# A change to a kernel

A Trainium2 kernel in raw Bass. Each change is traced through the code before it is run; then its result is given, and at the end why.

## The inputs

From the reference program:

~~~python
kernel_name = 'mk_gnn_ffn_d2_gnn_r32_4585e9'
~~~

The reference program's inputs, by name, type and shape:

~~~text
x: float32 [3125, 256]
src: int32 [50000]
dst: int32 [50000]
edge_weight: float32 [50000]
L0_gnn_weight: float32 [256, 256]
L0_gnn_bias: float32 [256]
L0_ffn_sW1: float32 [256, 256]
L0_ffn_sb1: float32 [256]
L0_ffn_sW2: float32 [256, 128]
L0_ffn_sb2: float32 [128]
L0_ffn_sW3: float32 [128, 256]
L0_ffn_sb3: float32 [256]
L0_ffn_eW1: float32 [4, 256, 128]
L0_ffn_eb1: float32 [4, 128]
L0_ffn_eW2: float32 [4, 128, 64]
L0_ffn_eb2: float32 [4, 64]
L0_ffn_eW3: float32 [4, 64, 256]
L0_ffn_eb3: float32 [4, 256]
L0_ffn_gW: float32 [256, 4]
L0_ffn_gb: float32 [4]
L1_gnn_weight: float32 [4, 256, 64]
L1_gnn_att_src: float32 [1, 4, 64]
L1_gnn_att_dst: float32 [1, 4, 64]
L1_gnn_bias: float32 [256]
L1_ffn_router_w: float32 [32, 256]
L1_ffn_router_b: float32 [32]
L1_ffn_W1: float32 [32, 256, 64]
L1_ffn_b1: float32 [32, 64]
L1_ffn_W2: float32 [32, 64, 256]
L1_ffn_b2: float32 [32, 256]
~~~

## The kernel

This version passes the check below. Parts that the changes do not touch are left out, as marked.

~~~python
from contextlib import ExitStack
import concourse.bass as bass
from concourse import mybir
ALU = mybir.AluOpType
ACT = mybir.ActivationFunctionType
AX = mybir.AxisListType
F32 = mybir.dt.float32
BF16 = mybir.dt.bfloat16
I32 = mybir.dt.int32
LEVEL = 99
D = 256
NB = 25
BN = 125
N = NB * BN
EP = 125
EC = 400
E = EP * EC
SUB = 4
G = 128 * SUB
LOG_G = G.bit_length() - 1
IPH = 2
T = SUB * IPH
NI = -(-((E + NB * (G - 1)) // G) // (2 * IPH)) * 2 * IPH
PACK = 32
NH = NI // IPH
SC = 8
NSC = EC // SC
H = 4
# ... lines 29 to 31 left out
S1 = H * C1 + H
SA = H * C1
CH = 5
CT = CH * BN
NC = NB // CH
# ... lines 37 to 43 left out
BIG = 2.0 ** 100
# ... lines 45 to 52 left out
        self.start, self.base, self.n = start, start, 0
# ... lines 54 to 58 left out
        self.base, self.n = self.start + turn * per, 0
# ... lines 60 to 62 left out
        self.base, self.n = self.start, 0
# ... lines 64 to 77 left out
def gnn_moe_kernel(nc, x, src, dst, edge_weight, g0_w, g0_b, sW1, sb1, sW2, sb2, sW3, sb3, eW1, eb1, eW2, eb2,
                   eW3, eb3, gW, gb, g1_w, g1_as, g1_ad, g1_b, r_w, r_b, W1, b1, W2, b2, out):
    buckets = [nc.dram_tensor("edges_by_dst", [E + G, 4], F32, kind="Internal").ap(),
               nc.dram_tensor("edges_by_src", [E + G, 2], F32, kind="Internal").ap()]
# ... lines 82 to 84 left out
    with ctx:
        def sb(name, shape, dt=F32):
            return ctx.enter_context(nc.sbuf_tensor(name, shape, dt))
# ... lines 88 to 92 left out
        x_rows = sb("x_rows", [BN, NB, D])
        rows = sb("rows", [BN, NB, S1])
        acc_all = sb("acc_all", [128, NB * SA])
        tmp_all = sb("tmp_all", [128, NB * D])
        acc, tmp = acc_all[0:BN, :], tmp_all[0:BN, :]
        acc3 = acc.rearrange("p (b f) -> p b f", f=SA)
        tmp3 = tmp.rearrange("p (b f) -> p b f", f=D)
        W1_s = acc_all[:, 0:2 * 2048].rearrange("p (k n) -> p k n", k=2)
        W2_s = tmp_all[:, 0:16 * D].rearrange("p (m n) -> p m n", n=D)
        X = rows[:, :, 0:D]
        X0 = acc3[:, :, 0:D]
        parts0 = [acc[:, i * NB * SP // 2:(i + 1) * NB * SP // 2].bitcast(BF16) for i in range(2)]
        parts0.append(tmp[:, 0:NB * SP // 2].bitcast(BF16))
        iota_row = sb("iota_row", [128, BN])
        ident = sb("ident", [128, 128])
        ident_b = sb("ident_b", [128, 128], BF16)
        before = sb("before", [EP, EP], BF16)
# ... lines 110 to 113 left out
        pad = sb("pad", [128, SUB, 4])
# ... lines 115 to 122 left out
        marks = sb("marks", [128, 20])
        blk_i = [sb(f"blk_i{i}", [128, NB], I32) for i in range(2)]
        item_base = [sb(f"item_base{i}", [128, NI]) for i in range(2)]
        item_pair = [sb(f"item_pair{i}", [128, NH], I32) for i in range(2)]
        item_first = [sb(f"item_first{i}", [128, NI], I32) for i in range(2)]
        item_f = sb("item_f", [128, NI])
# ... lines 129 to 134 stand in the diff
        work = sb("work", [128, WORK])
        at = [0]
        def cut(n, parts=128, dt=F32):
            v = work[0:parts, at[0]:at[0] + n]
            at[0] += n
            assert at[0] <= WORK, at[0]
            return v if dt is F32 else v.bitcast(dt)
# ... lines 142 to 145 left out
        ge = rows[0:EP, :, :].rearrange("p b f -> p (b f)")[:, 0:(NB + 1) * EC // 2].bitcast(BF16)
        ge = ge.rearrange("p (h t) -> p h t", t=EC)
        hot = acc[0:EP, 0:NB * EC // 2].bitcast(BF16)
        hot3 = hot.rearrange("p (h t) -> p h t", t=EC)
        at[0] = 0
        far0 = [cut(T * SP).rearrange("p (j f) -> p j f", f=SP) for _ in range(3)]
        hot_w = cut(T * BN).rearrange("p (j n) -> p j n", n=BN)
        hot_e0 = [cut(T * BN // 2, 128, BF16).rearrange("p (j n) -> p j n", n=BN) for _ in range(3)]
        hot_n0 = [cut(T * 64, BN, BF16) for _ in range(3)]
        ebuf0 = [cut(T * 4) for _ in range(3)]
        local0 = [cut(T) for _ in range(3)]
        es = [cut(T) for _ in range(16)]
        nd = [cut(T) for _ in range(3)]
        gram = [cut(T) for _ in range(3)]
        at[0] = 0
        far1 = [cut(T * S1).rearrange("p (j f) -> p j f", f=S1) for _ in range(3)]
        hot_e = [cut(T * BN).rearrange("p (j n) -> p j n", n=BN) for _ in range(3)]
        hot_n = [cut(T * 64, BN, BF16) for _ in range(3)]
# ... lines 164 to 170 stand in the diff
        adT = cut(T * 64, 3 * H, BF16)
        tile_max = [cut(T * H, BN).rearrange("p (j h) -> p j h", h=H) for _ in range(3)]
        half_max = [cut(IPH * H, BN).rearrange("p (k h) -> p k h", h=H) for _ in range(6)]
        mn_rest = [cut(IPH * H, BN).rearrange("p (k h) -> p k h", h=H) for _ in range(2)]
        keep = [cut(IPH * H, BN).rearrange("p (k h) -> p k h", h=H) for _ in range(3)]
        a_parts = cut(NB * H * 3 // 2, BN, BF16)
        a_rest = cut(NB * H, BN)
        node_e = cut(IPH * H * 3, BN, BF16).rearrange("p (k h s) -> p k h s", h=2 * H, s=3)
        at[0] = 0
        stage = cut(CH * D, BN)
        stage3 = stage.rearrange("p (b f) -> p b f", f=D)
        xT = cut(2 * CT).rearrange("p (k n) -> p k n", k=2)
        PN = PARTS[0][1] * BN
        route = [cut(CH * 32, BN).rearrange("p (b e) -> p b e", e=32) for _ in range(6)]
        r1 = [cut(CH, BN) for _ in range(3)]
# ... lines 186 to 197 left out
        sc = [sb(f"sc{i}", [BN, NB]) for i in range(16)]
# ... lines 199 to 208 left out
        g1_att = sb("g1_att", [128, 2, 256])
        g1_s = sb("g1_s", [128, 2, SA + 2 * H])
        g1_b_s = sb("g1_b_s", [128, 256])
        rw_n, rw_T, rb_s = tmp_all[0:32, 0:D], sb("rw_T", [128, 2, 32]), sb("rb_s", [128, 32])
# ... lines 213 to 219 stand in the diff
                 "dense_left acc_free tmp_free mm_act read_act mm_dve read_dve logit_mm gates_ready gates_turned gT_ready out_ready out_stored").split()
        S = {n: sem(n) for n in names}
        block = ctx.enter_context(nc.Block())
        def wide(v, n):
            return v.unsqueeze(2).to_broadcast([v.shape[0], v.shape[1], n])
        @block.sync
        def _(sp):
            def load(to, of, signal):
                sp.dma_start(to, of, allow_slow_non_contiguous=True).then_inc(S[signal], 16)
            def row(v, parts):
                return v.unsqueeze(0).to_broadcast([parts, v.shape[0]])
# ... lines 231 to 233 left out
            load(x_rows[:, :, :], x.rearrange("(b p) f -> p b f", p=BN), "x_loaded")
# ... lines 235 to 237 left out
            load(buckets[0][E:E + G, :].rearrange("(p j) w -> p j w", j=SUB), pad[:, :, :], "pads_written")
            load(buckets[1][E:E + G, :].rearrange("(p j) w -> p j w", j=SUB), pad[:, :, 0:2], "pads_written")
# ... lines 240 to 249 left out
            load(sb2_s[:, :], sb2.unsqueeze(1), "w1_loaded")
# ... lines 251 to 260 left out
            def scatter_staging(which):
                wid = (4, 2)[which]
# ... lines 263 to 283 left out
            def item_loads(which, bufs, name, used):
                wid = (4, 2)[which]
                bucketed(which)
                sem_name, per = used
                def load_slot(n, slot, free=None):
# ... lines 289 to 292 left out
                    for k in range(IPH):
                        sp.dma_start(bufs[slot][:, k * SUB * wid:(k + 1) * SUB * wid],
                                     buckets[which][bass.ds(firsts[k], G), :].rearrange("(p j) w -> p (j w)", j=SUB))\
                          .then_inc(S[f"{name}_{slot}"], 16)
# ... lines 297 to 326 left out
            if LEVEL < 99:
# ... lines 328 to 330 left out
                sp.wait_ge(S["table0_written"], 16)
        @block.gpsimd
        def _(pool):
# ... lines 334 to 366 left out
            def scatter(which):
                wid = (4, 2)[which]
# ... lines 369 to 377 left out
            def gather(which, table, width, bufs, to, names, sums_base):
                wid = (4, 2)[which]
                pool.wait_ge(S[f"table{which}_written"], 16)
                def slot_rows(slot, landed, free=None):
                    pool.wait_ge(S[f"{names[0]}_{slot}"], landed)
# ... lines 383 to 385 left out
                    for j in range(T):
                        pool.indirect_dma_start(
                            out=to[slot][:, j, 0:width], out_offset=None, in_=table,
                            in_offset=bass.IndirectOffsetOnAxis(ap=bufs[slot].bitcast(I32)[:, j * wid:j * wid + 1], axis=0))\
                            .then_inc(S[f"{names[1]}_{slot}"], 16)
# ... lines 391 to 405 left out
        def _(pe):
# ... lines 407 to 427 left out
            def turn0(n, slot):
                pe.wait_ge(S["hot_e_ready"], n + 1)
# ... lines 430 to 434 left out
            def turn(n, par):
                pe.wait_ge(S["hot_e_ready"], n + 1 + NH)
                pe.wait_ge(S["hot_n_ready"], n + 1 + NH)
# ... lines 438 to 440 left out
            def sums1(n, slot, k):
                pe.wait_ge(S["msg_ready"], n * 2 + k + 1)
                pe.wait_ge(S["sum_read"], n * 2 + k + 2 * NH + 1)
# ... lines 444 to 520 left out
            def turn_chunk(i, base):
                pe.wait_ge(S["stage_ready"], i + 1 + base)
# ... lines 523 to 529 left out
                mm.then_inc(S["stage_turned"], 1)
# ... lines 531 to 627 left out
            rows_flat = rows[:, :, :].rearrange("p b f -> p (b f)")
            if LEVEL >= 2:
                pe.wait_ge(S["parts_ready"], 1)
# ... lines 631 to 636 left out
            if LEVEL >= 3:
                with pe.Fori(0, NC) as i:
                    project(i, 0, 0, g0_T, D)
            if LEVEL >= 4:
                pe.wait_ge(S["w1_loaded"], 16 * W1_LOADS)
                with pe.Fori(0, NC) as i:
                    experts0(i)
            if LEVEL >= 5:
                pe.wait_ge(S["w_turn"], 2)
                with pe.Fori(0, NC) as i:
                    project(i, 2 * NC, 9 * NC + NC * CH, g1_s, SA + 2 * H)
            if LEVEL >= 6:
# ... lines 649 to 654 left out
                for k in range(IPH):
                    sums1(NH - 1, (NH - 1) % 3, k)
            if LEVEL >= 7:
                pe.wait_ge(S["w4_loaded"], 48)
                with pe.Fori(0, NC) as i:
                    experts1(i)
        @block.scalar
        def _(act):
            asked = Count()
            def serve(*calls):
                act.wait_ge(S["ask"], asked.next())
                for c in calls[:-1]:
                    c()
                calls[-1]().then_inc(S["answer"], 1)
            def copy(to, of):
                return act.activation(to, of, ACT.Copy)
            act.wait_ge(S["w_turned"], 1)
# ... lines 672 to 680 stand in the diff
            serve(lambda: act.activation(ball2[:, 3:4], ball2[:, 1:2], ACT.Tanh))
            def hot_copies0(n, slot):
                act.wait_ge(S["turned"], n + 1)
                copy(hot_n0[slot], bank[0][:, :].bitcast(BF16)[0:BN, :]).then_inc(S["hot_n_ready"], 1)
            def hot_copies(n, par):
                act.wait_ge(S["turned"], n + 1 + NH)
                for q in range(2):
                    last = copy(hot_n[par][:, q * 512:(q + 1) * 512], bank[q][0:BN, :])
                last.then_inc(S["hot_n_ready"], 1)
                for q in range(2):
                    last = act.activation(pen[par][:, q * 512:(q + 1) * 512], bank[q][0:BN, :], ACT.Copy, scale=BIG, bias=-BIG)
                last.then_inc(S["pen_ready"], 1)
# ... lines 693 to 696 left out
            def edges0(n, slot, lap, left):
                if left >= 2:
                    hot_copies0(n + 2, (slot + 2) % 3)
                if left >= 1:
                    near_norms(n + 1, (slot + 1) % 3, range(5, T))
                serve(lambda: act.activation(es[15], es[14], ACT.Ln))
                if left >= 2:
                    near_norms(n + 2, (slot + 2) % 3, range(5))
            def edges1(n, slot, lap, left):
                serve(lambda: act.activation(keep[slot], half_max[5], ACT.Exp))
                serve(lambda: act.activation(ad[3], ad[3], ACT.Exp))
                if left >= 1:
                    ad_copy(n + 1)
                if left >= 2:
# ... lines 711 to 714 left out
            def xT_copies(i, base):
                act.wait_ge(S["stage_turned"], i + 1 + base + 1)
                for p, (b0, nb) in enumerate(PARTS):
                    last = copy(xT[:, 0, b0 * BN:(b0 + nb) * BN], bank[p][:, 0:nb * BN])
                last.then_inc(S["xT_act"], 1)
# ... lines 720 to 722 left out
            def experts0(i):
                xT_copies(i, NC)
                serve(lambda: act.activation(route[3][:, :, 0:4], route[3][:, :, 0:4], ACT.Exp))
                serve(lambda: act.activation(route[5][:, :, 0:4], route[5][:, :, 0:4], ACT.Exp))
# ... lines 727 to 752 left out
            if LEVEL >= 3:
                serve(lambda: act.activation(tmp3, X, ACT.Square))
                serve(lambda: act.activation(sc[5][:, :], sc[5][:, :], ACT.Tanh))
                serve(lambda: act.activation(tmp3, X, ACT.Square))
                with act.Fori(0, NC) as i:
                    xT_copies(i, 0)
                serve(lambda: act.activation(tmp3, X, ACT.Square))
                serve(lambda: act.activation(sc[11][:, :], sc[11][:, :], ACT.Ln))
                serve(lambda: act.activation(sc[6][:, :], sc[6][:, :], ACT.Tanh))
                serve(lambda: act.activation(tmp3, X, ACT.Square))
                serve(lambda: act.activation(tmp3, X, ACT.Square))
# ... lines 764 to 776 stand in the diff
                act.dma_start(table1.rearrange("(b p) f -> p b f", p=BN), rows[:, :, :]).then_inc(S["table1_written"], 16)
            if LEVEL >= 6:
                hot_copies(0, 0)
                ad_copy(0)
# ... lines 781 to 787 stand in the diff
        def _(dve):
            own, asked = Count(), Count()
            def do(ins, meanwhile=None):
                ins.then_inc(S["dve_step"], 1)
                count = own.next()
                if meanwhile:
                    meanwhile()
                dve.wait_ge(S["dve_step"], count)
            def ask(ins):
                ins.then_inc(S["ask"], 1)
                dve.wait_ge(S["answer"], asked.next())
            tt, ts, stt = dve.tensor_tensor, dve.tensor_scalar, dve.scalar_tensor_tensor
            def total(to, of):
                do(dve.tensor_reduce(to, of, AX.X, ALU.add))
            def root(to, v, t, beside=None, meanwhile=None):
                for i in range(11):
# ... lines 804 to 809 left out
                    elif i % 3 == 0:
                        ins = stt(t, t, 0.5, v, ALU.mult, ALU.mult)
                    else:
                        ins = stt(to, to, 0.5, t, ALU.mult, ALU.add)
# ... lines 814 to 816 left out
            def series(p, s2):
                do(ts(p, s2, SERIES[6], None, ALU.mult))
                for k in range(5, 0, -1):
                    do(stt(p, p, SERIES[k], s2, ALU.add, ALU.mult))
            for k, (name, v) in enumerate(START.items()):
                dve.memset(marks[:, k:k + 1], 0.0).then_inc(S[name], v)
# ... lines 823 to 833 left out
            def bucket(which):
                do(tt(ge, key[which].unsqueeze(1).to_broadcast([EP, NB + 1, EC]),
                      bounds[0:EP, :].unsqueeze(2).to_broadcast([EP, NB + 1, EC]), ALU.is_ge))
                tt(hot3, ge[:, 0:NB, :], ge[:, 1:NB + 1, :], ALU.subtract).then_inc(S["hot_ready"], 1)
                do(dve.memset(pos_f, 0.0))
                with dve.Fori(0, NB // CH) as i:
                    own.enter(i, 4 * CH)
                    for c in range(CH):
# ... lines 842 to 844 left out
                        do(dve.tensor_tensor_scan(incl, a[:, 0:EC], ones_row[:, :], ends[:, bass.ds(h, 1)], ALU.add, ALU.mult))
                        do(dve.tensor_copy(ends[:, bass.ds(h + 1, 1)], incl[:, EC - 1:EC]))
# ... lines 847 to 849 left out
                        do(tt(pos_v, pos_v, hot[:, bass.ds(h * EC, EC)], ALU.mult))
# ... lines 851 to 854 left out
                do(tt(cnt[:, 0:NB], ends[:, 1:], ends[:, 0:NB], ALU.subtract))
# ... lines 856 to 860 left out
                do(stt(base, past, -float(G), ends[:, :], ALU.mult, ALU.add))
                do(dve.memset(step[:, NB - 1:NB], 0.0))
                do(tt(step[:, 0:NB - 1], base[:, 1:NB], base[:, 0:NB - 1], ALU.subtract))
                do(tt(item_ge, item_no[:, :].unsqueeze(2).to_broadcast([128, NI, NB]),
                      past[:, 1:].unsqueeze(1).to_broadcast([128, NI, NB]), ALU.is_ge))
                total(item_base[which][:, :], item_ge)
                do(tt(item_ge, item_ge, step[:, 0:NB].unsqueeze(1).to_broadcast([128, NI, NB]), ALU.mult))
                total(item_f[:, :], item_ge)
                do(stt(item_f[:, :], item_no[:, :], float(G), item_f[:, :], ALU.mult, ALU.add))
                do(ts(item_first[which][:, :], item_f[:, :], float(E), None, ALU.min))
                do(ts(item_base[which][:, :], item_base[which][:, :], float(NB - 1), None, ALU.min))
                pair = item_base[which][:, :].rearrange("p (n k) -> p n k", k=IPH)
                do(stt(item_pair[which][:, :], pair[:, :, 1], float(PACK), pair[:, :, 0], ALU.mult, ALU.add))
                ts(item_base[which][:, :], item_base[which][:, :], float(BN), None, ALU.mult).then_inc(S["items_ready"], 1)
# ... lines 875 to 891 stand in the diff
            dve.wait_ge(S["w0_loaded"], 32)
            do(dve.tensor_tensor_reduce(out=junk_b[:, :], in0=ball[:, :], in1=ball[:, :], scale=1.0, scalar=0.0,
                                        op0=ALU.mult, op1=ALU.add, accum_out=ball2[:, 0:1]))
            do(ts(ball2[:, 0:1], ball2[:, 0:1], MIN_NORM ** 2, None, ALU.max))
            root(ball2[:, 1:2], ball2[:, 0:1], ball2[:, 2:3])
            ask(ts(ball2[:, 1:2], ball2[:, 1:2], MIN_NORM, None, ALU.max))
            do(dve.reciprocal(ball2[:, 2:3], ball2[:, 1:2]))
            do(tt(ball2[:, 3:4], ball2[:, 3:4], ball2[:, 2:3], ALU.mult))
            do(ts(ball[:, :], ball[:, :], ball2[:, 3:4], None, ALU.mult))
# ... lines 901 to 927 stand in the diff
                if j == 0:
                    dve.wait_ge(S[f"got0_{slot}"], landed)
                dve.wait_ge(S["nd_read"], n * T + (j + 1))
                near = bank[1 + j % 5][:, 0:D]
                dve.tensor_tensor_reduce(out=near, in0=far0[slot][:, j, 0:D], in1=near, scale=1.0, scalar=0.0,
                                         op0=ALU.mult, op1=ALU.add, accum_out=gram[slot][:, j:j + 1])\
                    .then_inc(S["dot_read"], 1)
            def edges0(n, slot, lap, left):
# ... lines 936 to 942 stand in the diff
                def add_before(k):
                    return (lambda: add_sums0(n - 1, k, blocks[k])) if left != NH - 1 else None
                dve.wait_ge(S["dot_read"], (n + 1) * T)
# ... lines 946 to 951 left out
                do(tt(den, den, t1, ALU.add), nodes(0))
                do(ts(den, den, MIN_NORM, None, ALU.max), nodes(1))
                do(dve.reciprocal(den, den), nodes(2))
                tt(a_over, a, den, ALU.mult)
                do(tt(b, b, den, ALU.mult), nodes(3))
                if left != NH - 1:
# ... lines 958 to 962 left out
                do(stt(u, v, -2.0, u, ALU.mult, ALU.add))
# ... lines 964 to 968 left out
                def by_series(i):
                    if i == 0:
                        return ts(p, ser, SERIES[6], None, ALU.mult)
                    if i <= 5:
                        return stt(p, p, SERIES[6 - i], ser, ALU.add, ALU.mult)
                    if i == 6:
                        return ts(near, ser, SERIES_BELOW, None, ALU.is_lt)
                    if i == 7:
                        return stt(p, p, 1.0, near, ALU.add, ALU.mult)
# ... lines 978 to 987 left out
                tt(es[14], u, q, ALU.mult).then_inc(S["ask"], 1)
# ... lines 989 to 992 left out
                dve.wait_ge(S["answer"], asked.next())
                do(tt(v, es[15], far_w, ALU.mult))
                do(tt(v, v, p, ALU.add))
                for k in range(IPH):
                    c = slice(k * SUB, (k + 1) * SUB)
                    tt(hot_w[:, c, :], hot_e0[slot][:, c, :], wide(v[:, c], BN), ALU.mult).then_inc(S["hot_w_ready"], 1)
            def add_sums0(n, k, b):
                dve.wait_ge(S["sum_mm"], n * 2 + (k + 1))
# ... lines 1001 to 1007 stand in the diff
                for k in range(IPH):
# ... lines 1009 to 1022 stand in the diff
                do(ts(to[:, :, :, 0], mn, 1.0, None, ALU.mult))
                do(tt(mn_rest[0], mn, to[:, :, :, 0], ALU.subtract))
                do(ts(to[:, :, :, 1], mn_rest[0], 1.0, None, ALU.mult))
                do(tt(mn_rest[1], mn_rest[0], to[:, :, :, 1], ALU.subtract))
                ts(to[:, :, :, 2], mn_rest[1], 1.0, None, ALU.mult).then_inc(S["top_ready"], 1)
                tt(mn, mo, mn, ALU.subtract).then_inc(S["ask"], 1)
                asked.next()
            def split_ad(slot, q):
                a = far1[slot][:, :, SA:SA + H]
                if q == 0:
                    return ts(ad12[:, :, :, 0], a, 1.0, None, ALU.mult)
                if q == 1:
                    return tt(ad[0], a, ad12[:, :, :, 0], ALU.subtract)
                if q == 2:
                    return ts(ad12[:, :, :, 1], ad[0], 1.0, None, ALU.mult)
                if q == 3:
                    return tt(ad[1], ad[0], ad12[:, :, :, 1], ALU.subtract)
                return ts(ad12[:, :, :, 2], ad[1], 1.0, None, ALU.mult)
            def weigh(n, slot, lap, left):
                far, far_next = far1[slot], (slot + 1) % 3
                if left >= 1:
                    dve.wait_ge(S[f"got_{far_next}"], lap(1) * (16 * T) + 16 * T)
# ... lines 1045 to 1047 left out
                do(dve.tensor_reduce(own_s, bank[3][:, 0:T * 6 * H].rearrange("p (j e s) -> p j e s", e=2 * H, s=3),
                                     AX.X, ALU.add))
                if left >= 1:
                    split_ad(far_next, 2)
                do(tt(ad[2], far[:, :, SA:SA + H], own_s[:, :, 0:H], ALU.add))
                if left >= 1:
                    split_ad(far_next, 3)
                do(stt(ad[3], ad[2], 0.2, ad[2], ALU.mult, ALU.max))
                tt(ad[3], ad[3], own_s[:, :, H:], ALU.subtract).then_inc(S["ask"], 1)
                if left >= 1:
                    split_ad(far_next, 4).then_inc(S["ad_split"], 1)
                dve.wait_ge(S["answer"], asked.next())
                for k in range(IPH):
                    rows_k = far[:, k * SUB:(k + 1) * SUB, 0:SA].rearrange("p j (h c) -> p j h c", h=H)
                    tt(rows_k, rows_k, ad[3][:, k * SUB:(k + 1) * SUB, :].unsqueeze(3).to_broadcast([128, SUB, H, C1]),
                       ALU.mult).then_inc(S["msg_ready"], 1)
            def tops(n, slot, tiles):
                for j in tiles:
                    dve.wait_ge(S["max_mm"], n * T + (j + 1))
                    dve.tensor_reduce(tile_max[slot][:, j, :], bank[4 + j % 2][0:BN, :].rearrange("p (h e) -> p h e", h=H),
                                      AX.X, ALU.max).then_inc(S["max_read"], 1)
            def rescale(n, slot, k, b):
                dve.wait_ge(S["sum_read"], n * 2 + (k + 1 + 2 * NH) + 1)
                to = acc[:, bass.ds(b * SA, SA)].rearrange("p (h c) -> p h c", h=H)
                return tt(to, to, wide(keep[slot][:, k, :], C1), ALU.mult)
            def add_sums1(n, k, b):
                to = acc[:, bass.ds(b * SA, SA)]
                dve.wait_ge(S["sum_mm"], n * 2 + (k + 1 + 2 * NH))
                tt(to, to, bank[6 + k][0:BN, 0:SA], ALU.add).then_inc(S["sum_read"], 1)
# ... lines 1077 to 1083 stand in the diff
                    def next_tops(*tiles):
                        return (lambda: tops(n + 1, next_slot, tiles)) if left >= 1 else None
                    if left < NH - 1:
                        do(rescale(n - 1, slot_before, k, before[k]), next_tops(2 * k, 2 * k + 1))
                        add_sums1(n - 1, k, before[k])
                    elif left >= 1:
# ... lines 1090 to 1098 stand in the diff
                do(dve.tensor_copy(part[0], rest))
                dve.wait_ge(S["table0_written"], 16)
                do(tt(rest, rest, part[0], ALU.subtract))
                do(dve.tensor_copy(part[1], rest))
                do(tt(rest, rest, part[1], ALU.subtract))
# ... lines 1104 to 1111 stand in the diff
                for k, b in enumerate(item_regs(0, NH - 1)):
                    add_sums0(NH - 1, k, b)
                dve.wait_ge(S["sum_read"], 2 * NH + 2)
            def per_row(to, v, by, op=ALU.mult):
                return tt(to, v, wide(by[:, :], D), op)
            def of_row(r, to, v, op=ALU.mult):
                return tt(to, v, r[0:BN, :].unsqueeze(1).to_broadcast([BN, NB, D]), op)
            def artanh(v, out, t):
# ... lines 1120 to 1124 left out
                ask(tt(sc[11][:, :], p, q, ALU.mult))
                do(ts(s2, s2, SERIES_BELOW, None, ALU.min))
                series(p, s2)
                do(stt(p, p, 1.0, v, ALU.add, ALU.mult))
                do(ts(out, sc[11][:, :], 0.5, None, ALU.mult))
                do(tt(p, p, out, ALU.subtract))
# ... lines 1131 to 1138 left out
            def xT_copies(i, base):
                dve.wait_ge(S["stage_turned"], i + 1 + base + 1)
                for p, (b0, nb) in enumerate(PARTS):
                    last = dve.tensor_copy(xT[:, 1, b0 * BN:(b0 + nb) * BN], bank[2 + p][:, 0:nb * BN])
# ... lines 1143 to 1158 stand in the diff
                ask(tt(X, X, tmp3, ALU.add))
                total(a2, tmp3)
                do(tt(tmp3, X0, X, ALU.mult))
                total(xa, tmp3)
# ... lines 1163 to 1172 left out
                ask(ts(th, th, 0.5, None, ALU.mult))
# ... lines 1174 to 1189 left out
                do(per_row(X, X, sc[8]))
                do(per_row(tmp3, X0, sc[7]))
                ask(tt(X, X, tmp3, ALU.add))
                total(u2, tmp3)
                do(dve.memset(t5, 1.0))
                with dve.Fori(0, NC) as i:
                    stage_rows(i, 0, rows_flat, sc[12], S1)
                    xT_copies(i, 0)
                    for b in range(CH):
                        dve.wait_ge(S["mm_dve"], i * CH + (b + 1))
                        ts(rows_flat[:, bass.ds(i * (CH * S1) + b * S1, D)], bank[4 + b % 4][0:BN, 0:D], 1.0, None, ALU.mult)\
# ... lines 1201 to 1231 left out
                do(per_row(X, X, sc[7]))
                do(tt(tmp3, wide(c4, D), ball[0:BN, :].unsqueeze(1).to_broadcast([BN, NB, D]), ALU.mult))
                ask(tt(X, X, tmp3, ALU.add))
                total(m2, tmp3)
                ask(ts(X, X, 0.0, None, ALU.max))
                total(mb, tmp3)
                hn, k, rn, un, f = sc[2][:, :], sc[3][:, :], sc[4][:, :], sc[5][:, :], sc[7][:, :]
# ... lines 1239 to 1241 left out
                artanh(t6, k, (t5, t7, sc[6][:, :]))
# ... lines 1243 to 1246 left out
                ask(dve.tensor_copy(sc[6][:, :], un))
                do(dve.reciprocal(un, un))
                do(tt(f, sc[6][:, :], un, ALU.mult))
# ... lines 1250 to 1255 left out
                do(per_row(tmp3, X, sc[7]))
                do(tt(x_rows[:, :, :], x_rows[:, :, :], tmp3, ALU.add))
            def add_blocks0(i, p, b0, nb):
                for b in range(nb):
                    n = (0, 5)[p] + 2 + b
                    dve.wait_ge(S["mm_dve"], NC * CH + i * 9 + (n + 1))
# ... lines 1262 to 1268 stand in the diff
                do(tt(g, bank[0][0:BN, 0:CH * 4].rearrange("p (b e) -> p b e", e=4),
                      gb_s[0:BN, :].unsqueeze(1).to_broadcast([BN, CH, 4]), ALU.add))
                do(dve.tensor_reduce(r1[0], g, AX.X, ALU.max))
                ask(tt(sel, g, wide(r1[0], 4), ALU.subtract))
                total(r1[1], sel)
                do(dve.reciprocal(r1[1], r1[1]))
                do(tt(e, sel, wide(r1[1], 4), ALU.mult))
                do(dve.memset(m, 0.0))
                for c in range(4):
                    one = e[:, :, c:c + 1].to_broadcast([BN, CH, 4])
                    do(tt(t4, one, e, ALU.is_gt))
                    do(tt(m, m, t4, ALU.add))
                    if c < 3:
                        do(tt(t4[:, :, c + 1:], one[:, :, c + 1:], e[:, :, c + 1:], ALU.is_equal))
                        do(tt(m[:, :, c + 1:], m[:, :, c + 1:], t4[:, :, c + 1:], ALU.add))
                do(ts(m, m, 2.0, None, ALU.is_lt))
                do(dve.tensor_reduce(r1[0], e, AX.X, ALU.max))
                ask(tt(w, e, wide(r1[0], 4), ALU.subtract))
                do(tt(w, w, m, ALU.mult))
                total(r1[1], w)
                do(dve.reciprocal(r1[1], r1[1]))
                dve.memset(route[0][:, :, 4:5], 1.0)
                tt(route[0][:, :, 0:4], w, wide(r1[1], 4), ALU.mult).then_inc(S["gates_ready"], 1)
                dve.wait_ge(S["gates_turned"], i + 1)
                for p, (b0, nb) in enumerate(PARTS):
                    last = dve.tensor_copy(gT[:, b0 * BN:(b0 + nb) * BN], bank[1 + p][0:5, 0:nb * BN])
                last.then_inc(S["gT_ready"], 1)
# ... lines 1296 to 1303 left out
            if LEVEL >= 4:
                norm_stats()
                with dve.Fori(0, NC) as i:
# ... lines 1307 to 1312 left out
            if LEVEL >= 5:
                for which in range(2):
                    if which == 0:
# ... lines 1316 to 1318 left out
                        do(dve.tensor_copy(g1_s[:, :, 0:SA].rearrange("p k (h c) -> p k h c", h=H)[:, :, :, 0:64], g1_n))
                    for k in range(2):
                        do(tt(junk_b[:, :], g1_n[:, k, :, :].rearrange("p h c -> p (h c)"), g1_att[:, which, :], ALU.mult))
                        do(dve.tensor_reduce(g1_s[:, k, SA + which * H:SA + which * H + H],
                                             junk_b[:, :].rearrange("p (h c) -> p h c", h=H), AX.X, ALU.add))
                norm_stats()
# ... lines 1325 to 1331 stand in the diff
                        ts(rows_flat[:, bass.ds(i * (CH * S1) + b * S1, S1)], bank[4 + b % 4][0:BN, 0:S1], 1.0, None, ALU.mult)
                        dve.tensor_copy(a_src[:, bass.ds(i * (CH * H) + b * H, H)], bank[4 + b % 4][0:BN, S1:S1 + H])\
                            .then_inc(S["read_dve"], 1)
                dve.wait_ge(S["read_dve"], 9 * NC + 2 * NC * CH + 1)
                dve.memset(rows[:, :, 0:SA].rearrange("p b (h c) -> p b h c", h=H)[:, :, :, C1 - 1], 1.0)\
                    .then_inc(S["table1_ready"], 1)
                do(dve.memset(acc, 0.0))
                dve.memset(marks[:, 17:18], 0.0).then_inc(S["dense_left"], 1)
            if LEVEL >= 6:
                a_part = a_parts.rearrange("p (q s) -> p q s", s=3)
                do(ts(a_part[:, :, 0], a_src[:, :], 1.0, None, ALU.mult))
                do(tt(a_rest, a_src[:, :], a_part[:, :, 0], ALU.subtract))
# ... lines 1344 to 1351 stand in the diff
                split_ad(0, 4).then_inc(S["ad_split"], 1)
                tops(0, 0, range(T))
                edge_steps(dve, edges1, (own, 3 * STEPS1), (asked, 6))
                for k, b in enumerate(item_regs(1, NH - 1)):
                    do(rescale(NH - 1, (NH - 1) % 3, k, b))
                    add_sums1(NH - 1, k, b)
                dve.wait_ge(S["sum_read"], 4 * NH + 2)
                sums4 = acc.rearrange("p (q c) -> p q c", c=C1)
                den = a_src[:, :]
                do(ts(den, sums4[:, :, C1 - 1], 1e-16, None, ALU.max))
                do(dve.reciprocal(den, den))
                do(tt(tmp.rearrange("p (q c) -> p q c", c=64), sums4[:, :, 0:64], wide(den, 64), ALU.mult))
                dve.memset(marks[:, 14:15], 0.0).then_inc(S["acc_free"], 1)
# ... lines 1365 to 1371 stand in the diff
                do(tt(lg, bank[0][0:BN, 0:CH * 32].rearrange("p (b e) -> p b e", e=32),
                      rb_s[0:BN, :].unsqueeze(1).to_broadcast([BN, CH, 32]), ALU.add))
                do(dve.tensor_reduce(r1[0], lg, AX.X, ALU.max))
                do(tt(eq, lg, wide(r1[0], 32), ALU.is_equal))
                do(stt(no, iota_row[0:BN, 0:32].unsqueeze(1).to_broadcast([BN, CH, 32]), -32.0, eq, ALU.add, ALU.mult))
                do(dve.tensor_reduce(r1[1], no, AX.X, ALU.min))
                do(tt(hot_r, no, wide(r1[1], 32), ALU.is_equal))
                tt(hot_r, hot_r, eq, ALU.mult).then_inc(S["gates_ready"], 1)
                dve.wait_ge(S["gates_turned"], NC + 1 + i)
                for p, (b0, nb) in enumerate(PARTS):
                    dve.tensor_copy(rT[:, b0 * BN:(b0 + nb) * BN], bank[1 + p][0:32, 0:nb * BN])
                    last = dve.tensor_copy(rTb[:, b0 * BN:(b0 + nb) * BN], bank[1 + p][0:32, 0:nb * BN])
                last.then_inc(S["gT_ready"], 1)
                before_p = 2 * NC * CH + 9 * NC
                for p, (b0, nb) in enumerate(PARTS):
# ... lines 1387 to 1392 left out
                    for b in range(nb):
                        k = (0, 19)[p] + 16 + b
                        dve.wait_ge(S["mm_dve"], before_p + 1 + i * 37 + k)
                        to = x_flat[:, bass.ds((i * CH + b0 + b) * D, D)]
                        stt(to, bank[6 + k % 2][0:BN, 0:D], 0.0, to, ALU.max, ALU.add).then_inc(S["read_dve"], 1)
            if LEVEL >= 7:
                norm_stats()
                dve.memset(marks[:, 15:16], 0.0).then_inc(S["tmp_free"], 1)
                with dve.Fori(0, NC) as i:
# ... lines 1402 to 1405 left out
            dve.memset(marks[:, 16:17], 0.0).then_inc(S["out_ready"], 1)
# ... lines 1407 to 1410 left out
def kernel(**inputs):
# ... lines 1412 to 1417 left out
    for name in _INS:
        a = _np.ascontiguousarray(inputs[name])
        arrays[f"in_{name}_dram"] = a
        args.append(nc.dram_tensor(f"in_{name}_dram", a.shape, _mybir.dt.from_np(a.dtype), kind="ExternalInput").ap())
    args.append(nc.dram_tensor("out_dram", (N, D), _mybir.dt.float32, kind="ExternalOutput").ap())
# ... lines 1423 to 1425 left out
~~~

## The check

Each version is built for the chip and then run in the instruction-level simulator with its race detector on. The run must end, and the outputs must be finite and agree with the reference within bounds. A version can fail by a data race, a semaphore race, a deadlock, NaN or inf, wrong values, a read of memory that it has not written, or a refusal by the build. The simulator fills memory that was never written with NaN and refuses most reads of bytes that still belong to an earlier tile.

## Change 1, to the kernel above

~~~diff
--- before.py
+++ after.py
@@ -129,6 +129,7 @@
         stage_pos = [sb(f"stage_pos{i}", [EP, SC], I32) for i in range(2)]
         stage_pay = [sb(f"stage_pay{i}", [EP, SC * 4]) for i in range(2)]
         junk_b = tmp_all[:, 0:D]
+        stats = sb("stats", [BN, NB * 6])[:, :]
         top = sb("top", [BN, NB * H])
         a_src = sb("a_src", [BN, NB * H])
         WORK = 13060
@@ -164,7 +165,7 @@
         pen = [pay[0][:, :, :].rearrange("p t w -> p (t w)")[0:BN, i * T * 64:(i + 1) * T * 64].bitcast(BF16)
                for i in range(3)]
         ebuf = [cut(T * 2) for _ in range(3)]
-        local1 = cut(T)
+        local1 = [cut(T) for _ in range(3)]
         ad = [cut(T * H).rearrange("p (j h) -> p j h", h=H) for _ in range(4)]
         own_s = cut(T * 2 * H).rearrange("p (j e) -> p j e", e=2 * H)
         ad12 = cut(T * 6, 128, BF16).rearrange("p (j h s) -> p j h s", h=H, s=3)
@@ -213,7 +214,7 @@
         b1_s, b2_s = sb("b1_s", [128, 16]), sb("b2_s", [32, 256])
         names = ("cleared edges_loaded x_loaded w0_loaded w1_loaded w2_loaded w3_loaded w4_loaded pads_written consts "
                  "dve_step keys_ready hot_ready rank_mm rank_free pos_ready items_ready staged_0 staged_1 "
-                 "scattered_0 scattered_1 ask answer table0_ready table0_written parts_ready table1_ready table1_written "
+                 "scattered_0 scattered_1 ask answer table0_ready table0_written parts_ready stats_ready rows_ready table1_ready table1_written "
                  "ebuf0_0 ebuf0_1 ebuf0_2 got0_0 got0_1 got0_2 ebuf_0 ebuf_1 ebuf_2 got_0 got_1 got_2 hot_w_ready hot_e_ready turned hot_n_ready dot_mm nd_read dot_read "
                  "coef_ready sum_mm sum_read ad_split ad_turned ad_copied pen_ready max_mm "
                  "max_read top_ready edge_mm msg_ready w_turn w_turned stage_ready stage_turned xT_act xT_dve "
@@ -672,9 +673,6 @@
             copy(g0_T[:, :, :].rearrange("p k n -> p (k n)"), bank[0][:, :])
             act.wait_ge(S["w_turned"], 2)
             copy(rw_T[:, :, :].rearrange("p k n -> p (k n)"), bank[1][:, 0:64]).then_inc(S["w_turn"], 1)
-            def ln_square():
-                serve(lambda: act.activation(tmp3, X, ACT.Square))
-            ln_square()
             serve(lambda: act.activation(tmp3, X, ACT.Square))
             act.wait_ge(S["table0_ready"], 1)
             act.dma_start(table0.rearrange("(b p) f -> p b f", p=BN), rows[:, :, 0:S0]).then_inc(S["table0_written"], 16)
@@ -764,13 +762,11 @@
                 serve(lambda: act.activation(sc[11][:, :], sc[11][:, :], ACT.Ln))
                 serve(lambda: act.activation(sc[6][:, :], sc[6][:, :], ACT.Tanh))
             if LEVEL >= 4:
-                ln_square()
                 with act.Fori(0, NC) as i:
                     asked.enter(i, 2)
                     experts0(i)
                 asked.leave(NC, 2)
             if LEVEL >= 5:
-                ln_square()
                 with act.Fori(0, NC) as i:
                     xT_copies(i, 2 * NC)
                 act.wait_ge(S["table1_ready"], 1)
@@ -781,7 +777,6 @@
                 hot_copies(1, 1)
                 edge_steps(act, edges1, (asked, 6))
             if LEVEL >= 7:
-                ln_square()
                 with act.Fori(0, NC) as i:
                     experts1(i)
         @block.vector
@@ -875,17 +870,37 @@
                 dve.wait_ge(S["items_ready"], which + 1)
             bucket(0)
             bucket(1)
+            rows_flat = rows[:, :, :].rearrange("p b f -> p (b f)")
+            x_flat = x_rows[:, :, :].rearrange("p b f -> p (b f)")
             def norm_stats():
-                total(sc[0][:, :], x_rows[:, :, :])
-                do(ts(sc[0][:, :], sc[0][:, :], -1.0 / D, None, ALU.mult))
-                ask(tt(X, x_rows[:, :, :], wide(sc[0][:, :], D), ALU.add))
-                total(sc[1][:, :], tmp3)
+                with dve.Fori(0, NC) as i:
+                    for b in range(CH):
+                        last = dve.bn_stats(stats[:, bass.ds(i * (CH * 6) + b * 6, 6)], x_flat[:, bass.ds(i * (CH * D) + b * D, D)])
+                    last.then_inc(S["stats_ready"], 1)
+                norms.append(1)
+                dve.wait_ge(S["stats_ready"], NC * len(norms))
+                st = stats.rearrange("p (b e) -> p b e", e=6)
+                tt(sc[1][:, :], st[:, :, 2], st[:, :, 5], ALU.add)
+                tt(sc[0][:, :], st[:, :, 1], st[:, :, 4], ALU.add)
+                do(tt(sc[2][:, :], st[:, :, 1], st[:, :, 4], ALU.subtract))
+                do(tt(sc[2][:, :], sc[2][:, :], sc[2][:, :], ALU.mult))
+                do(stt(sc[1][:, :], sc[2][:, :], D / 4.0, sc[1][:, :], ALU.mult, ALU.add))
+                ts(sc[0][:, :], sc[0][:, :], -0.5, None, ALU.mult)
                 do(ts(sc[1][:, :], sc[1][:, :], 1.0 / D, EPS, ALU.mult, ALU.add))
                 root(sc[2][:, :], sc[1][:, :], sc[3][:, :])
                 do(dve.reciprocal(sc[4][:, :], sc[2][:, :]))
+            def normed_rows(to, i):
+                for b in range(CH):
+                    last = ts(to(b), x_flat[:, bass.ds(i * (CH * D) + b * D, D)], sc[0][:, bass.ds(i * CH + b, 1)],
+                              sc[4][:, bass.ds(i * CH + b, 1)], ALU.add, ALU.mult)
+                return last
+            norms = []
             dve.wait_ge(S["x_loaded"], 16)
             norm_stats()
-            ask(tt(X, X, wide(sc[4][:, :], D), ALU.mult))
+            with dve.Fori(0, NC) as i:
+                normed_rows(lambda b: rows_flat[:, bass.ds(i * (CH * S1) + b * S1, D)], i).then_inc(S["rows_ready"], 1)
+            dve.wait_ge(S["rows_ready"], NC)
+            ask(dve.memset(marks[:, 15:16], 0.0))
             dve.tensor_reduce(rows[:, :, D], tmp3, AX.X, ALU.add).then_inc(S["table0_ready"], 1)
             dve.wait_ge(S["table0_ready"], 1)
             do(dve.tensor_copy(sc[15][:, :], rows[:, :, D]))
@@ -901,27 +916,20 @@
             do(dve.tensor_tensor_reduce(out=junk_b[:, :], in0=ball[:, :], in1=ball[:, :], scale=1.0, scalar=0.0,
                                         op0=ALU.mult, op1=ALU.add, accum_out=ball2[:, 4:5]))
             PIECES = 4
-            def own_nodes0(n, slot, lap, piece=None):
-                local = local0[slot]
+            def own_nodes(which, n, slot, lap, piece=None):
+                wid, name, buf, local, hot = ((4, "ebuf0", ebuf0, local0, hot_e0), (2, "ebuf", ebuf, local1, hot_e))[which]
+                buf, local, hot = buf[slot], local[slot], hot[slot]
                 if piece is None or piece == 0:
-                    dve.wait_ge(S[f"ebuf0_{slot}"], lap * (16 * IPH) + 16 * IPH)
+                    dve.wait_ge(S[f"{name}_{slot}"], lap * (16 * IPH) + 16 * IPH)
                     do(tt(local.rearrange("p (k j) -> p k j", k=IPH),
-                          ebuf0[slot].rearrange("p (k j w) -> p k j w", k=IPH, w=4)[:, :, :, 1],
-                          item_base[0][:, bass.ds(n * IPH, IPH)].unsqueeze(2).to_broadcast([128, IPH, SUB]), ALU.subtract))
+                          buf.rearrange("p (k j w) -> p k j w", k=IPH, w=wid)[:, :, :, 1],
+                          item_base[which][:, bass.ds(n * IPH, IPH)].unsqueeze(2).to_broadcast([128, IPH, SUB]), ALU.subtract))
                 for q in (range(PIECES) if piece is None else [piece]):
                     c = slice(q * (T // PIECES), (q + 1) * (T // PIECES))
-                    last = tt(hot_e0[slot][:, c, :], iota_row[:, :].unsqueeze(1).to_broadcast([128, T // PIECES, BN]),
+                    last = tt(hot[:, c, :], iota_row[:, :].unsqueeze(1).to_broadcast([128, T // PIECES, BN]),
                               wide(local[:, c], BN), ALU.is_equal)
                     if q == PIECES - 1:
                         last.then_inc(S["hot_e_ready"], 1)
-            def own_nodes1(n, slot, lap):
-                dve.wait_ge(S["hot_e_ready"], n + NH)
-                dve.wait_ge(S[f"ebuf_{slot}"], lap * (16 * IPH) + 16 * IPH)
-                do(tt(local1.rearrange("p (k j) -> p k j", k=IPH),
-                      ebuf[slot].rearrange("p (k j w) -> p k j w", k=IPH, w=2)[:, :, :, 1],
-                      item_base[1][:, bass.ds(n * IPH, IPH)].unsqueeze(2).to_broadcast([128, IPH, SUB]), ALU.subtract))
-                tt(hot_e[slot], iota_row[:, :].unsqueeze(1).to_broadcast([128, T, BN]), wide(local1, BN), ALU.is_equal)\
-                    .then_inc(S["hot_e_ready"], 1)
             def item_regs(which, n):
                 return unpacked(dve, dve.value_load(item_pair[which][0:1, bass.ds(n, 1)], min_val=0, max_val=PACK * NB - PACK + NB - 1))
             def dot(n, slot, landed, j):
@@ -936,7 +944,7 @@
                 g, own_n, far_n = gram[slot], nd[slot], far0[slot][:, :, D]
                 w = ebuf0[slot].rearrange("p (j w) -> p j w", w=4)[:, :, 2]
                 def nodes(piece):
-                    return (lambda: own_nodes0(n + 2, (slot + 2) % 3, lap(2), piece)) if left >= 2 else None
+                    return (lambda: own_nodes(0, n + 2, (slot + 2) % 3, lap(2), piece)) if left >= 2 else None
                 def next_dot(j):
                     if left >= 1 and j < T:
                         dot(n + 1, (slot + 1) % 3, lap(1) * (16 * T) + 16 * T, j)
@@ -1001,7 +1009,7 @@
                 dve.wait_ge(S["sum_read"], n * 2 + (k + 1) + 1)
                 to = rows_flat[:, bass.ds(b * S1, S0)]
                 tt(to, to, bank[6 + k][0:BN, 0:S0], ALU.add).then_inc(S["sum_read"], 1)
-            def own_tops(n, slot):
+            def own_tops(n, slot, nodes):
                 new, old, top_v, a_v, mo, mn = half_max
                 blocks = item_regs(1, n)
                 dve.wait_ge(S["max_read"], n * T + T)
@@ -1009,14 +1017,14 @@
                     ts(a_v[:, k, :], a_src[:, bass.ds(blocks[k] * H, H)], 1.0, None, ALU.mult)
                     ts(node_e[:, k, 0:H, :].rearrange("p h s -> p (h s)"), a_parts[:, bass.ds(blocks[k] * (H * 3), H * 3)],
                        1.0, None, ALU.mult)
-                do(dve.tensor_reduce(new, tile_max[slot].rearrange("p (k j) h -> p k h j", k=IPH), AX.X, ALU.max))
+                do(dve.tensor_reduce(new, tile_max[slot].rearrange("p (k j) h -> p k h j", k=IPH), AX.X, ALU.max), nodes(0))
                 for k in range(IPH):
                     t = top[:, bass.ds(blocks[k] * H, H)]
                     ts(old[:, k, :], t, 1.0, None, ALU.mult)
-                    do(tt(top_v[:, k, :], t, new[:, k, :], ALU.max))
+                    do(tt(top_v[:, k, :], t, new[:, k, :], ALU.max), nodes(k + 1))
                     do(ts(t, top_v[:, k, :], 1.0, None, ALU.mult))
                 tt(old, old, a_v, ALU.add)
-                do(tt(top_v, top_v, a_v, ALU.add))
+                do(tt(top_v, top_v, a_v, ALU.add), nodes(3))
                 stt(mo, old, 0.2, old, ALU.mult, ALU.max)
                 do(stt(mn, top_v, 0.2, top_v, ALU.mult, ALU.max))
                 to = node_e[:, :, H:, :]
@@ -1077,7 +1085,8 @@
             def edges1(n, slot, lap, left):
                 if left < NH - 1:
                     before = item_regs(1, n - 1)
-                own_tops(n, slot)
+                own_tops(n, slot, lambda piece: (lambda: own_nodes(1, n + 2, (slot + 2) % 3, lap(2), piece))
+                         if left >= 2 else None)
                 weigh(n, slot, lap, left)
                 next_slot, slot_before = (slot + 1) % 3, (slot + 2) % 3
                 for k in range(IPH):
@@ -1090,9 +1099,6 @@
                         tops(n + 1, next_slot, (2 * k, 2 * k + 1))
                 if left >= 1:
                     tops(n + 1, next_slot, range(4, T))
-                if left >= 2:
-                    own_nodes1(n + 2, slot_before, lap(2))
-            rows_flat = rows[:, :, :].rearrange("p b f -> p (b f)")
             if LEVEL >= 2:
                 part = [v.rearrange("p (b f) -> p b f", f=SP)[:, :, 0:S0] for v in parts0]
                 rest = rows[:, :, 0:S0]
@@ -1104,8 +1110,8 @@
                 do(dve.tensor_copy(part[2], rest))
                 dve.memset(rest, 0.0).then_inc(S["parts_ready"], 1)
                 dve.wait_ge(S["parts_ready"], 1)
-                own_nodes0(0, 0, 0)
-                own_nodes0(1, 1, 0)
+                own_nodes(0, 0, 0, 0)
+                own_nodes(0, 1, 1, 0)
                 for j in range(T):
                     dot(0, 0, 16 * T, j)
                 edge_steps(dve, edges0, (own, 3 * STEPS0), (asked, 3))
@@ -1143,16 +1149,19 @@
                 last.then_inc(S["xT_dve"], 1)
             def chunk(v, i, stride, width=D):
                 return v[:, bass.ds(i * (CH * stride), CH * stride)].rearrange("p (b f) -> p b f", f=stride)[:, :, 0:width]
-            x_flat = x_rows[:, :, :].rearrange("p b f -> p (b f)")
             def stage_rows(i, base, v, by, stride):
                 dve.wait_ge(S["stage_turned"], i + base + 1)
                 tt(stage3, chunk(v, i, stride), by[:, bass.ds(i * CH, CH)].unsqueeze(2).to_broadcast([BN, CH, D]),
                    ALU.mult).then_inc(S["stage_ready"], 1)
+            def stage_normed(i, base):
+                dve.wait_ge(S["stage_turned"], i + base + 1)
+                normed_rows(lambda b: stage[:, b * D:(b + 1) * D], i).then_inc(S["stage_ready"], 1)
             if LEVEL >= 3:
                 n_b, a2, xa, y2, xy, th, t2, c1, c2, den, u2 = (sc[q][:, :] for q in (15, *range(1, 11)))
                 t5, t6, t7 = sc[12][:, :], sc[13][:, :], sc[14][:, :]
-                do(tt(X0, x_rows[:, :, :], wide(sc[0][:, :], D), ALU.add))
-                do(tt(X0, X0, wide(sc[4][:, :], D), ALU.mult))
+                with dve.Fori(0, NC) as i:
+                    normed_rows(lambda b: acc[:, bass.ds(i * (CH * SA) + b * SA, D)], i).then_inc(S["rows_ready"], 1)
+                dve.wait_ge(S["rows_ready"], 2 * NC)
                 do(tt(tmp3, X0, wide(rows[:, :, D], D), ALU.mult))
                 do(ts(sc[0][:, :], n_b, -1.0, 1.0, ALU.mult, ALU.add))
                 do(tt(X, X, wide(sc[0][:, :], D), ALU.mult))
@@ -1262,7 +1271,7 @@
                     to = x_flat[:, bass.ds((i * CH + b0 + b) * D, D)]
                     tt(to, to, bank[6 + n % 2][0:BN, 0:D], ALU.add).then_inc(S["read_dve"], 1)
             def experts0(i):
-                stage_rows(i, NC, rows_flat, sc[4], S1)
+                stage_normed(i, NC)
                 xT_copies(i, NC)
                 g, m, e, sel, t4, w = (v[:, :, 0:4] for v in route)
                 dve.wait_ge(S["logit_mm"], i + 1)
@@ -1325,7 +1334,7 @@
                 do(dve.memset(top[:, :], -BIG))
                 dve.memset(marks[:, 18:19], 0.0).then_inc(S["w_turn"], 1)
                 with dve.Fori(0, NC) as i:
-                    stage_rows(i, 2 * NC, rows_flat, sc[4], S1)
+                    stage_normed(i, 2 * NC)
                     xT_copies(i, 2 * NC)
                     for b in range(CH):
                         dve.wait_ge(S["mm_dve"], i * CH + (b + 1 + 9 * NC + NC * CH))
@@ -1344,8 +1353,8 @@
                 do(ts(a_part[:, :, 1], a_rest, 1.0, None, ALU.mult))
                 do(tt(a_rest, a_rest, a_part[:, :, 1], ALU.subtract))
                 do(ts(a_part[:, :, 2], a_rest, 1.0, None, ALU.mult))
-                own_nodes1(0, 0, 0)
-                own_nodes1(1, 1, 0)
+                own_nodes(1, 0, 0, 0)
+                own_nodes(1, 1, 1, 0)
                 dve.wait_ge(S["got_0"], 16 * T)
                 for q in range(4):
                     do(split_ad(0, q))
@@ -1365,7 +1374,7 @@
                 do(of_row(g1_b_s, tmp3, tmp3, ALU.add))
                 do(tt(x_rows[:, :, :], x_rows[:, :, :], tmp3, ALU.add))
             def experts1(i):
-                stage_rows(i, 3 * NC, rows_flat, sc[4], S1)
+                stage_normed(i, 3 * NC)
                 xT_copies(i, 3 * NC)
                 hot_r, lg, eq, no, v, _ = route
                 dve.wait_ge(S["logit_mm"], NC + 1 + i)
~~~

### Trace

1. Inventory, in diff order.
- New SBUF tensor `stats` [125, 150] fp32.
- `local1` goes from one [128, 8] cut to three.
- New semaphores `stats_ready` and `rows_ready`.
- Scalar engine: `ln_square` and its four calls go (start, levels 4, 5 and 7).
- `norm_stats` is rewritten with `bn_stats` and no longer asks. `normed_rows` is new, and the first `X` is built in a loop.
- `own_nodes0` and `own_nodes1` merge into `own_nodes(which, ...)`. The wait on `hot_e_ready` at `n + NH` goes.
- `own_tops` takes `nodes` and runs pieces 0 to 3 between its own steps. The `own_nodes1(n + 2, slot_before, lap(2))` at the end of `edges1` goes.
- `rows_flat` and `x_flat` are defined earlier. `X0` is built by a loop, and `stage_normed` replaces `stage_rows` with base NC, 2·NC and 3·NC.

2. Statistics arithmetic. `bn_stats` over 256 elements gives two triples, and the code uses fields 1, 2, 4 and 5 as two means and two sums of squared deviations of 128 elements each. The joint sum is M2a + M2b + (128·128/256)·d² = M2a + M2b + 64·d², and `D / 4.0` is 64. The mean is (a+b)/2, negated by `-0.5`. `1.0 / D` and `EPS` follow. The Trainium skill does not give the field order; under the ordinary one the values are right.

3. Are the statistics ordered? Each of the NC = 5 trips adds 1 to `stats_ready`, and the waits are 5, 10, 15 and 20 through `len(norms)`. `norms = []` stands before the first call. The `tt` into `sc[1]` and `sc[0]` is followed by a `do` on the later `sc[2]` write. The DVE is a strict FIFO, so that completion covers them before the `stt` reads `sc[1]`. `ts(sc[0], ..., -0.5)` is covered by the next `do`. No hazard here.

4. Ask and answer counts. At the start there were two asks (one in `norm_stats`, one on the multiply) against two serves. Now there is one ask, on `memset(marks[:, 15:16])`, against one serve. That ask follows `wait_ge(rows_ready, 5)`, so the ScalarE Square reads finished `X`. Levels 4, 5 and 7 lose one on each side. Counts agree.

5. `normed_rows` operands: SBUF input and output, with two [125, 1] fp32 pointer scalars of one dtype, which is the requirement. Offsets: the last trip's last block is i=4, b=4, block 24; 24·264+256 lies inside 25·264 in `rows`, and 24·260+256 inside `acc`. `X0` waits for `rows_ready` 10, the second set of five. `sc[0]` and `sc[4]` are read before `ts(sc[0], n_b, ...)` rewrites `sc[0]`.

6. Does `stage_normed` read rows already changed by the experts? At trip i it reads chunk i of `x_rows`, and the add blocks of trips below i wrote only other chunks. Its own adds wait on `mm_dve` for products that depend on this stage. It holds no `do`, so the step counts of the loops stand. Dropping the `X` write at levels 4, 5 and 7 leaves no printed reader: staging reads `x_flat`, and level 5 fills `rows` from PSUM.

7. Space in `work` for the second phase: far1 3·8·264 = 6336; hot_e 3000 gives 9336; hot_n 1536 gives 10872; ebuf 48, local1 24 gives 10944; ad 128, own_s 64, ad12 48, adT 512 gives 11696; tile_max 96, half_max 48, mn_rest 16, keep 24 gives 11880; a_parts 150, a_rest 100, node_e 24 gives 12154. That is below 13060. `stats` adds 600 bytes per partition; the total cannot be formed.

8. Step counter in `edges1`. The old `own_nodes1` held one `do`; `own_nodes` holds one too, in piece 0. Nested in `meanwhile`, the outer `do` takes count c, the inner c+1 and waits for it, and then the outer waits for c. Four pieces run: 0, k+1 for k = 0 and 1, then 3. Each is once only, and piece 3 increments `hot_e_ready` once per item.

9. Question: is the target of the moved write free? At item n the write goes to `hot_e[(slot + 2) % 3]`, which is the slot of item n-1. Take n = 4, slot 1: pieces for item 6 go to `hot_e[0]`, and item 3 used `hot_e[0]`. Its readers are `turn(3)` and the aggregation `sums1(3)`. The matmul lines of `sums1` are left out. Its waits are printed: `msg_ready` and `sum_read`, with nothing like `hot_w_ready`. In this phase the weight is multiplied into `far` itself (`tt(rows_k, rows_k, ad[3]...)`), and `work` has no `hot_w`. A sum over edges into nodes contracts over the 128 edge partitions, so the stationary operand must be edges by nodes. `hot_e` is the only such buffer; `hot_n` has nodes on partitions.

10. When does the DVE learn that `sums1(3)` has finished? At the latest in `add_sums1(3, k, ...)`, by `dve.wait_ge(S["sum_mm"], n * 2 + (k + 1 + 2 * NH))`. That runs inside `edges1(4)`, after `own_tops(4)` and `weigh(4)`. The old code rebuilt the slot at the end of `edges1(4)`, past both waits. The new code writes piece 0 right behind the first `tensor_reduce` of `own_tops(4)`.

11. Could another wait order it?
- `own_tops(4)` waits on `max_read` at 4T+T, the DVE's own increments, which rest on `max_mm` for item 4. Those were met by `tops(4, ...)` in `edges1(3)`.
- The tensor queue's tail does `sums1(NH - 1, ...)` after its loop, so the sums lag one item, and `sums1(3)` belongs to trip 4. That is behind trip 3's maxima.
- Piece 0 waits on `ebuf_0`, a DMA of item 6's edge words. The printed code ties no such load to `sum_mm`; the `free` condition's lines are left out.
- `do` waits cover the DVE alone.

`sums1(3)` may start once `msg_ready` and `sum_read` are met, with no order to the `hot[:, c, :]` write. The first phase is different: there the sums use `hot_w`, so of the tensor engine's work early rebuilding of `hot_e0` needs only the turn.

12. First and last trips. At n = 0 the target is slot 2, with no prior item, so it is safe. At n = 1 the write for item 3 goes to `hot_e[0]`, and `sums1(0)` is confirmed only later in `edges1(1)`: the first exposed trip. A middle trip is the same, and the last two trips have `left < 2` and write nothing.

13. Other places of this hunk. The `local1` triple removes reuse between neighbours. Removing the `hot_e_ready` wait costs nothing for DVE-only buffers, but it never covered the matmul reads either. The earlier increment only lets `turn(n + 2)` start sooner, so no cycle appears. Wrong sums would be possible too, as a result of the same early rebuild.

14. Weighing. The statistics, ask counts and space hold up. The rebuild of `hot_e` for n+2 is unordered against the tensor engine's aggregation of n-1 from the same slot. The forecast is that the race detector reports this write in SBUF first. The remaining doubt is in the hidden lines of `sums1`, of the tensor trip and of the load's free condition.

Verdict before the run: it fails with a data race (chance of passing: 9 in 100).

### Result

The version failed with a data race.

~~~text
RaceCondition: Single-core race (core 0)
WRITE(work) without proper synchronization with prior op READ(work) which is PE instruction #3340, but this WRITE is only synchronized with PE instructions through #3331.
Prior Instruction I-3033 :  PE Matmult wait:S[sum_read]>=R[PE_tmp_3030] out=[dt.float32@bank6_set:[[512, 125], [1, 260]]] in=[dt.float32@work_set:[[13060, 128], [1, 260]], dt.float32@work_set+6336:[[13060, 128], [1, 125]]] start_tensor_calc=True stop_tensor_calc=False tile_size=(128, 128) tile_position=(0, 0) 
Current Instruction I-8599 : DVE TensorTensor wait:S[dve_step]>=R[DVE_tmp_8596] out=[dt.float32@work_set+6336:[[13060, 128], [1, 250]]] in=[dt.float32@iota_row_set:[[125, 128], [0, 2], [1, 125]], dt.float32@work_set+10920:[[13060, 128], [1, 2], [0, 125]]] op=AluOpType.is_equal 
~~~

## Trying a fix

Steps 9 to 12 already found this fault: PE #3340 is the `sums1` read of `hot_e[0]` at work+6336, and I-8599 is the DVE's piece 0 writing columns 0 to 249 there from `own_tops`, synchronized only through PE #3331, before `add_sums1` waits on `sum_mm`.

~~~diff
--- before.py
+++ after.py
@@ -1010,5 +1010,5 @@
                 to = rows_flat[:, bass.ds(b * S1, S0)]
                 tt(to, to, bank[6 + k][0:BN, 0:S0], ALU.add).then_inc(S["sum_read"], 1)
-            def own_tops(n, slot, nodes):
+            def own_tops(n, slot):
                 new, old, top_v, a_v, mo, mn = half_max
                 blocks = item_regs(1, n)
@@ -1018,12 +1018,12 @@
                     ts(node_e[:, k, 0:H, :].rearrange("p h s -> p (h s)"), a_parts[:, bass.ds(blocks[k] * (H * 3), H * 3)],
                        1.0, None, ALU.mult)
-                do(dve.tensor_reduce(new, tile_max[slot].rearrange("p (k j) h -> p k h j", k=IPH), AX.X, ALU.max), nodes(0))
+                do(dve.tensor_reduce(new, tile_max[slot].rearrange("p (k j) h -> p k h j", k=IPH), AX.X, ALU.max))
                 for k in range(IPH):
                     t = top[:, bass.ds(blocks[k] * H, H)]
                     ts(old[:, k, :], t, 1.0, None, ALU.mult)
-                    do(tt(top_v[:, k, :], t, new[:, k, :], ALU.max), nodes(k + 1))
+                    do(tt(top_v[:, k, :], t, new[:, k, :], ALU.max))
                     do(ts(t, top_v[:, k, :], 1.0, None, ALU.mult))
                 tt(old, old, a_v, ALU.add)
-                do(tt(top_v, top_v, a_v, ALU.add), nodes(3))
+                do(tt(top_v, top_v, a_v, ALU.add))
                 stt(mo, old, 0.2, old, ALU.mult, ALU.max)
                 do(stt(mn, top_v, 0.2, top_v, ALU.mult, ALU.max))
@@ -1086,6 +1086,5 @@
                 if left < NH - 1:
                     before = item_regs(1, n - 1)
-                own_tops(n, slot, lambda piece: (lambda: own_nodes(1, n + 2, (slot + 2) % 3, lap(2), piece))
-                         if left >= 2 else None)
+                own_tops(n, slot)
                 weigh(n, slot, lap, left)
                 next_slot, slot_before = (slot + 1) % 3, (slot + 2) % 3
@@ -1098,4 +1097,7 @@
                     elif left >= 1:
                         tops(n + 1, next_slot, (2 * k, 2 * k + 1))
+                    if left >= 2:
+                        for piece in (2 * k, 2 * k + 1):
+                            own_nodes(1, n + 2, slot_before, lap(2), piece)
                 if left >= 1:
                     tops(n + 1, next_slot, range(4, T))
~~~

Pieces 2k and 2k+1 cover the four tiles of half k, and each pair now follows the `sum_mm` wait of that half, so every old reader is finished. The single `do` of piece 0 and the one `hot_e_ready` increment per item remain, and space is unchanged. Waiting inside `own_tops` instead could deadlock if the sums follow work that needs `top_ready`. The remaining risk is a hidden ordering of `ebuf` or a later fault in level 7. Chance of passing: 85 in 100.

The patched version passed the check.

The run confirms that the refill behind the `sum_mm` waits passes the simulator's check; the patched version was not run on a chip. The patch cures the fault. It gives up the pieces inside `own_tops`. "each pair now follows the `sum_mm` wait of that half" fails at n = 0, where `left` is NH - 1 and no `add_sums1` runs, but slot 2 has no earlier item. That half k of the sums reads only the four tiles of half k is inferred, because the matmul lines of `sums1` are left out. The deadlock named for a wait inside `own_tops` is a guess at left-out tensor lines and was not run.

## Why change 1 failed

The deciding rule is the message's: a compute write needs a synchronized path from every earlier reader on another engine. The `dve_step` wait on the write covers the DVE's own steps alone. Before the change, both `sum_mm` waits of `add_sums1(n - 1, ...)` stood ahead of the refill and protected it. A chip could be harmed: the Trainium skill's architecture page calls unsynchronized concurrent access to one memory a real hazard. An overwritten one-hot would put messages on wrong nodes (not run).

The trace in hindsight. The forecast was right. Steps 9 and 10 decided it, and they hold. Step 7's sizes put `hot_e[0]` at 6336, which matches the message. Step 9 inferred the matmul operand because the lines of `sums1` are left out; the message shows it, with 125 columns. Step 11 rested on the hidden tensor trip and the hidden `free` condition of the load; the message shows that neither ordered this write. Step 2 took the usual `bn_stats` field order, and the patched version, which keeps it, settles that for the simulator. The merged `own_nodes` and the dropped `hot_e_ready` wait also stand in the patched version, though no run tested them alone.

To carry over. When the refill of a rotating buffer is moved earlier in a software-pipelined loop, name the last item that used the slot, each engine that reads it, and the wait that proves that read finished; then check that the new place is still behind that wait, or behind another that proves the same. A pattern that is safe in a sibling phase, where sums read `hot_w`, need not be safe where they read `hot_e` itself.
